# A change to a kernel

A Trainium2 kernel in raw Bass. Each change is traced through the code before it is run; then its result is given, and at the end why.

## The kernel

This version passes the check below. Parts that the changes do not touch are left out, as marked.

~~~python
from contextlib import ExitStack
import concourse.bass as bass
from concourse import mybir
ALU = mybir.AluOpType
ACT = mybir.ActivationFunctionType
BF16 = mybir.dt.bfloat16
F32 = mybir.dt.float32
I32 = mybir.dt.int32
F32R = mybir.dt.float32r
AX = mybir.AxisListType.X
P = 128
C = 128
B = 8
T = 2
H = 16
HD = 8
# ... lines 17 to 23 left out
PAD = 64
K_ID = 0
# ... lines 26 to 37 left out
K_END = K_LT + 128
R_LANE = 0
R_ROW = R_LANE + 128
R_TILE = R_ROW + 1
R_END = R_TILE + 2 * 16
def wait(eng, sem, value):
    if isinstance(value, int) and value <= 0:
        return
    eng.wait_ge(sem, value)
# ... lines 47 to 49 left out
    def __init__(self, eng, sem, start=0):
        self.eng, self.sem, self.n, self.it, self.per = eng, sem, start, None, 0
# ... lines 52 to 56 left out
        self.it, self.per, self.at = it, per, self.n
# ... lines 58 to 87 left out
    stats, mv = m["first_stats"], m["first_mv"]
    for t in range(T):
        last = nc.vector.bn_stats(stats[:, t, :], m["x"][:, t, :])
# ... lines 91 to 94 left out
        last = nc.vector.bn_aggr(mv[:, t, :], stats[:, t, :])
    last.then_inc(m["s_first_mv"], 1)
def first_rstd(nc, pool, m, i):
    mv, veps, rstd, shift = (m["first_" + n] for n in ("mv", "veps", "rstd", "shift"))
# ... lines 99 to 103 left out
    nc.gpsimd.tensor_tensor(rstd[:], veps[:, 0:T], m["mhalf"][:, 0:T], ALU.pow).then_inc(m["s_first_pool"], 1)
# ... lines 105 to 112 left out
    stats, mv = m["ff_stats"], m["ff_mv"]
    wait(dve, m["s_ff_rstd"], b)
    for t in range(T):
        last = nc.vector.bn_stats(stats[:, t, :], m["x"][:, T * b + t, :])
# ... lines 117 to 120 left out
        last = nc.vector.bn_aggr(mv[:, t, :], stats[:, t, :])
    last.then_inc(m["s_ff_mv"], 1)
def ff_rstd(nc, pool, m, b):
    mv, veps, rstd, shift = (m["ff_" + n] for n in ("mv", "veps", "rstd", "shift"))
# ... lines 125 to 130 left out
    nc.gpsimd.tensor_tensor(rstd[:, own], veps[:, 0:T], m["mhalf"][:, 0:T], ALU.pow).then_inc(m["s_ff_pow"], 1)
    pool.wait_ge(m["s_ff_pow"], b + 1)
    nc.gpsimd.tensor_tensor(shift[:, own], rstd[:, own], veps[:, T:2 * T], ALU.mult).then_inc(m["s_ff_rstd"], 1)
def setup(nc, io, m, loads):
    with ExitStack() as ctx:
        def sb(name, shape, dt=F32):
            return ctx.enter_context(nc.sbuf_tensor(name, shape, dt))
        def sem(name):
            return ctx.enter_context(nc.semaphore(name))
# ... lines 140 to 153 left out
        con, modT = m["con"], m["modT"]
        ident = con[:, K_ID:K_ID + 128]
# ... lines 156 to 238 left out
        def _(pe):
# ... lines 240 to 245 left out
            nc.tensor.transpose(ps[1][:, 0:128], m["wq0"][:], ident).then_inc(s_pe, 1)
            pe.wait_ge(s_dve, 2)
            for i in range(2):
# ... lines 249 to 253 left out
                if i == 0:
                    pe.wait_ge(s_dve, 3)
                    nc.tensor.matmul(ps[1][:, 128:160], wqT0[:], G[:].rearrange("p a h -> p (a h)"), start=True, stop=True)\
# ... lines 257 to 263 stand in the diff
    scale = float(HD) ** -0.5
    JOBS = [(0, "T", 1, 1), (0, "RT", -2, 0), (1, "KQ", 1, 0), (1, "R", -2, 1), (2, "LV", -1, 0), (2, "GA", 1, 1),
# ... lines 266 to 268 left out
    with ExitStack() as ctx:
        def sb(name, shape, dt=F32):
            return ctx.enter_context(nc.sbuf_tensor(f"a_{name}", shape, dt))
        def pb(name):
            return ctx.enter_context(nc.psum_tensor(f"a_{name}", [P, 512], F32))
        def sem(name):
            return ctx.enter_context(nc.semaphore(f"a_{name}"))
        stats, mv = sb("stats", [P, T, 6]), sb("mv", [P, T, 2])
        veps, rstd, negmean, shift = (sb(n, [P, T]) for n in ("veps", "rstd", "negmean", "shift"))
        xn = sb("xn", [P, T, C])
# ... lines 279 to 297 left out
        hT, GV, con, identb, modT, x = (m[k] for k in ["hT", "GV", "con", "identb", "modT", "x"])
        ident = con[:, K_ID:K_ID + 128]
        bankS = [pb(f"S{p}") for p in range(4)]
# ... lines 301 to 303 left out
        filled = {name: sem(f"{name}_filled") for name in NAMES}
        read = {name: sem(f"{name}_read") for name in NAMES}
        s_scores, s_shift, s_prob, s_tr, s_pT, s_pv, s_OL = [sem(n) for n in [
            "scores_ready", "shifted", "probs_ready", "probs_transposed", "pT_ready", "pv_done", "O_read"]]
        s_mv, s_xn, s_Kz, s_pool4, s_comb, s_rem, s_x = [sem(n) for n in [
            "stats_ready", "xn_ready", "keys_spread", "pooled_ready", "comb_ready", "latent_ready", "x_updated"]]
        s_lat, s_ones, s_placed, s_turned, s_taken = [sem(n) for n in [
            "latent_mask_ready", "ones_set", "values_placed", "later_weights_transposed", "later_weights_read"]]
        loads = m["loads"]
        block = ctx.enter_context(nc.Block())
        @block.sync
        def _(sp):
# ... lines 316 to 319 left out
            for a in range(2):
                at = (3 * a + 2) * B
# ... lines 322 to 336 left out
        def _(pool):
            link = m["pool_chain"] = Chain(pool, m["pool_chain"].sem, m["pool_chain"].n)
            link.per_pair = 2 * 6
            def normalise(b):
                pool.wait_ge(s_mv, b)
                wait(pool, filled["T"], b)
                settle(pool)
                nc.gpsimd.tensor_scalar_mul(negmean[:], mv[:, :, 0], -1.0)
                link(nc.gpsimd.tensor_scalar_add(veps[:], mv[:, :, 1], 1e-5))
                link(nc.gpsimd.tensor_tensor(rstd[:], veps[:], m["mhalf"][:, 0:T], ALU.pow))
                link(nc.gpsimd.tensor_tensor(shift[:], rstd[:], negmean[:], ALU.mult))
                link(nc.gpsimd.tensor_tensor(xn[:], x[:, bass.ds(T * b, T), :], rstd[:].unsqueeze(2).to_broadcast([P, T, C]), ALU.mult))
                nc.gpsimd.tensor_tensor(xn[:], xn[:], shift[:].unsqueeze(2).to_broadcast([P, T, C]), ALU.add).then_inc(s_xn, 1)
# ... lines 350 to 381 left out
            def combine(b):
# ... lines 383 to 386 left out
                nc.gpsimd.tensor_tensor(comb[:], local[:], remote[:], ALU.add).then_inc(s_comb, 1)
# ... lines 388 to 405 left out
            def slot(b, k, par):
                if k == 1 and has(b + 1, 0, B):
# ... lines 408 to 413 stand in the diff
                    normalise(b + 2)
                if k == 3 and isinstance(b, int) and b == -1:
                    constant_parts()
                    normalise(1)
                if k == 5 and has(b - 2, 0, B):
                    pool.wait_ge(read["Y"], b - 1)
                    xt = x[:, bass.ds(T * (b - 2), T), :]
                    nc.gpsimd.tensor_tensor(xt, xt, yg[:], ALU.add).then_inc(s_x, 1)
                if k == 5 and has(b + 1, 0, B):
                    place_values(b + 1, 1 - par)
            def prologue():
                nc.gpsimd.memset(yg[:], 0.0).then_inc(s_x, 1)
# ... lines 426 to 430 left out
        def _(dve):
            link = m["dve_chain"] = Chain(dve, m["dve_chain"].sem, m["dve_chain"].n)
            link.per_pair = 2 * (NU + 4)
            def stats_of(b):
                wait(dve, s_xn, b - 1)
                for t in range(T):
                    last = nc.vector.bn_stats(stats[:, t, :], x[:, T * b + t, :])
                link(last)
                settle(dve)
                for t in range(T):
                    last = nc.vector.bn_aggr(mv[:, t, :], stats[:, t, :])
                last.then_inc(s_mv, 1)
            def softmax_shift(n, b, k, r):
# ... lines 444 to 449 left out
                nc.vector.tensor_tensor(prob[:, r, :].rearrange("p (h k) -> p h k", h=8), s3,
                                        mx.unsqueeze(2).to_broadcast([P, 8, 64]), ALU.subtract).then_inc(s_shift, 1)
# ... lines 452 to 494 left out
            def gate_y(b):
                dve.wait_ge(filled["Y"], b + 1)
                dve.wait_ge(s_x, b + 1)
                nc.vector.tensor_tensor(yg[:], bank_of["Y"][:, 0:256].rearrange("p (t c) -> p t c", t=T),
                                        m["gates0"][:, 0, b, :].unsqueeze(1).to_broadcast([P, T, C]), ALU.mult).then_inc(read["Y"], 1)
            def slot(b, k, par):
# ... lines 501 to 504 left out
                if k == 2 and has(b, 0, B - 2):
                    stats_of(b + 2)
# ... lines 507 to 510 left out
                if k == 4 and has(b - 2, 0, B):
# ... lines 512 to 517 stand in the diff
                    nc.vector.tensor_copy(m["b1T"][:], bankO[:, 0:E * HC]).then_inc(s_taken, 1)
                if isinstance(b, int) and b == 1 and k == 5:
                    dve.wait_ge(loads["rows"], 16 * 3)
            def prologue():
                dve.wait_ge(loads["x"], 16)
                stats_of(1)
            run(dve, NU, slot, prologue, [link])
        @block.scalar
        def _(act):
            def evacuate(b, par, name):
                bank = bank_of[name]
                act.wait_ge(filled[name], b + 1)
                if name == "T":
                    wait(act, filled["V"], b)
                    wait(act, s_pool4, b)
                    last = nc.scalar.activation(hT[:, PAD:PAD + T * P], bank[:, 0:T * P], ACT.Identity,
                                                bias=modT[:, 0, 0, bass.ds(b, 1)], scale=modT[:, 0, 1, bass.ds(b, 1)])
                elif name == "KQ":
                    last = nc.scalar.copy(KQ[par][:].rearrange("p a k -> p (a k)"), bank[:])
                elif name == "GA":
                    last = nc.scalar.activation(GQT[par][0:64], bank[0:64, 0:256].rearrange("p (t q) -> p t q", t=T), ACT.Copy,
                                                scale=scale)
                elif name == "V":
# ... lines 541 to 544 left out
                    last = nc.scalar.activation(gz[par][:], v[:, :, C:C + 2 * H].rearrange("p t (a h) -> p a t h", a=2), ACT.Exp,
                                                scale=-1.0)
# ... lines 547 to 563 left out
            def slot(b, k, par):
# ... lines 565 to 568 left out
                if has(b, 0, B):
                    r = (NU * par + k) % 4
                    act.wait_ge(s_shift, NU * b + k + 1)
# ... lines 572 to 574 left out
                    wait(act, filled["LT"], b - 1)
                    nc.scalar.copy(OL[:], bankO[:]).then_inc(s_OL, 1)
# ... lines 577 to 582 stand in the diff
            def bank_free(b, i):
                own = [q for q in range(len(JOBS)) if JOBS[q][3] == JOBS[i][3]]
                if not isinstance(b, int):
# ... lines 586 to 593 left out
            def job(b, par, name):
                bank = bank_of[name]
                if name == "T":
                    first = isinstance(b, int) and b == 0
                    if not first:
                        pe.wait_ge(s_xn, b)
# ... lines 600 to 611 left out
                elif name == "LV":
                    pe.wait_ge(s_pT, NU * b + 6)
# ... lines 614 to 657 left out
            def scores(b, par):
                pe.wait_ge(s_Kz, b + 1)
                settle(pe)
                for t in range(T):
                    for j in range(J):
                        at = P * t + W * j
# ... lines 664 to 669 left out
            def latent_scores(b, t, par):
# ... lines 671 to 675 left out
                pe.wait_ge(s_shift, NU * b + t + 1)
                nc.tensor.matmul(bankS[t][:], GQT[par][:, t, :], GKm[par][:].rearrange("p h n -> p (h n)"), start=True, stop=True)\
                    .then_inc(s_scores, 1)
            def turn(n, r):
                pe.wait_ge(s_prob, n + 1)
                wait(pe, s_pT, n)
                for i in range(4):
                    last = nc.tensor.transpose(bankT[:, P * i:P * i + P], prob[:, r, P * i:P * i + P], ident)
                last.then_inc(s_tr, 1)
            def values(b, par):
                pe.wait_ge(s_pT, NU * b + 4)
                pe.wait_ge(s_placed, b + 1)
                wait(pe, s_OL, b)
                for g in range(2):
                    for t in range(T):
                        for j in range(J):
                            for c in range(4):
                                at = P * (2 * t + c % 2) + W * j
# ... lines 694 to 697 left out
            def slot(b, k, par):
# ... lines 699 to 709 left out
                for i, (at, name, db, _) in enumerate(JOBS):
# ... lines 711 to 713 left out
                    elif at == k and name != "LG" and has(b + db, 0, B):
                        bank_free(b, i)
                        job(b + db, (par + db) % 2, name)
                if k in (3, 4) and has(b + 1, 0, B):
# ... lines 718 to 723 stand in the diff
                        nc.tensor.transpose(bankT[:, 128 * i:128 * i + 128], m["wraw"][:, i, :], ident)
                    nc.tensor.transpose(bankO[:, 0:E * HC], m["b1row"][:], con[0:E * HC, 0:E * HC]).then_inc(s_turned, 1)
                    pe.wait_ge(s_taken, 1)
            run(pe, NU, slot, lambda: None)
def second_layer(nc, m, loads, out):
    W, KW, NU = 64, 128, 8
    VB = 32
# ... lines 731 to 733 left out
    with ExitStack() as ctx:
        def sb(name, shape, dt=F32):
            return ctx.enter_context(nc.sbuf_tensor(f"b_{name}", shape, dt))
        def pb(name):
            return ctx.enter_context(nc.psum_tensor(f"b_{name}", [P, 512], F32))
        def sem(name):
            return ctx.enter_context(nc.semaphore(f"b_{name}"))
        stats, mv = sb("stats", [P, T, 6]), sb("mv", [P, T, 2])
        veps, rstd, negmean, shift = (sb(n, [P, T]) for n in ("veps", "rstd", "negmean", "shift"))
        warm = sb("warm", [P, 2])
        xn = sb("xn", [P, T, C])
# ... lines 745 to 764 left out
        hT, con, identb, modT, x, rows = (m[k] for k in ["hT", "con", "identb", "modT", "x", "rows1"])
        wq, wk, wv, wo = (m["w1T"][:, i, :] for i in range(4))
        ident = con[:, K_ID:K_ID + 128]
        gu = ctx.enter_context(nc.psum_tensor("b_gu", [P, 4, 512], F32))
        bankS = [gu[:, p, :] for p in range(4)]
# ... lines 770 to 774 left out
        filled = {name: sem(f"{name}_filled") for name in NAMES}
        read = {name: sem(f"{name}_read") for name in NAMES}
        s_scores, s_shift, s_prob, s_tr, s_pT, s_pv, s_OL = [sem(n) for n in [
            "scores_ready", "shifted", "probs_ready", "probs_transposed", "pT_ready", "pv_done", "O_read"]]
        s_mv, s_xn, s_Kz, s_attended, s_ones = [sem(n) for n in [
            "stats_ready", "xn_ready", "keys_spread", "attended", "ones_set"]]
        s_wT, s_wTe, s_xT, s_xTe, s_gu, s_sg, s_u, s_uT, s_uTe, s_y, s_yg, s_x, s_fxn, s_h, s_out = [sem(n) for n in [
# ... lines 782 to 791 left out
        def _(pool):
            link = m["pool_chain"] = Chain(pool, m["pool_chain"].sem, m["pool_chain"].n)
            def normalise(b):
                pool.wait_ge(s_mv, b)
                wait(pool, filled["T"], b)
                settle(pool)
                nc.gpsimd.tensor_scalar_mul(negmean[:], mv[:, :, 0], -1.0)
                link(nc.gpsimd.tensor_scalar_add(veps[:], mv[:, :, 1], 1e-5))
                link(nc.gpsimd.tensor_tensor(rstd[:], veps[:], m["mhalf"][:, 0:T], ALU.pow))
                link(nc.gpsimd.tensor_tensor(shift[:], rstd[:], negmean[:], ALU.mult))
                settle(pool)
                link(nc.gpsimd.tensor_tensor(xn[:], x[:, bass.ds(T * b, T), :], rstd[:].unsqueeze(2).to_broadcast([P, T, C]), ALU.mult))
                nc.gpsimd.tensor_tensor(xn[:], xn[:], shift[:].unsqueeze(2).to_broadcast([P, T, C]), ALU.add).then_inc(s_xn, 1)
# ... lines 805 to 888 left out
            def stats_of(b):
                wait(dve, s_xn, b - 1)
                dve.wait_ge(m["s_mix"], b + 1)
                for t in range(T):
                    last = nc.vector.bn_stats(stats[:, t, :], x[:, T * b + t, :])
                link(last)
                settle(dve)
                for t in range(T):
                    last = nc.vector.bn_aggr(mv[:, t, :], stats[:, t, :])
                last.then_inc(s_mv, 1)
# ... lines 899 to 1012 left out
            def normalise(b):
                act.wait_ge(m["s_ff_rstd"], b + 1)
                wait(act, s_h, b)
                for t in range(T):
                    at = T * b + t
                    last = nc.scalar.activation(fxn[:, t, :], x[:, at, :], ACT.Identity, bias=m["ff_shift"][:, at:at + 1],
                                                scale=m["ff_rstd"][:, at:at + 1])
                last.then_inc(s_fxn, 1)
# ... lines 1021 to 1143 left out
            def turn(n, r):
                pe.wait_ge(s_prob, n + 1)
                wait(pe, s_pT, n)
                for i in range(4):
                    last = nc.tensor.transpose(bankT[:, P * i:P * i + P], prob[:, r, P * i:P * i + P], ident)
                last.then_inc(s_tr, 1)
# ... lines 1150 to 1274 left out
def build(nc, io, out):
    with ExitStack() as ctx:
        def sb(name, shape, dt=F32):
            return ctx.enter_context(nc.sbuf_tensor(name, shape, dt))
# ... lines 1279 to 1288 left out
            "hT": sb("hT", [P, PAD + T * P + PAD]), "mhalf": sb("mhalf", [P, 2]),
            "GV": [sb(f"GV{k}", [P, 4, 32]) for k in range(2)],
        }
        loads = {k: ctx.enter_context(nc.semaphore(f"ld_{k}")) for k in ["x", "ffn", "q", "rows", "w1", "mod", "fill"]}
        m["loads"] = loads
        for name, shape in [("stats", [P, T, 6]), ("mv", [P, T, 2]), ("veps", [P, 2 * T]), ("rstd", [P, T]), ("shift", [P, T]),
                            ("xn", [P, T, C])]:
            m["first_" + name] = sb("first_" + name, shape)
        for name, shape in [("stats", [P, T, 6]), ("mv", [P, T, 2]), ("veps", [P, 2 * T]), ("rstd", [P, B * T]), ("shift", [P, B * T])]:
            m["ff_" + name] = sb("ff_" + name, shape)
        for name in ["s_ff_stats", "s_ff_mv", "s_ff_veps", "s_ff_pow", "s_ff_rstd"]:
            m[name] = ctx.enter_context(nc.semaphore(name))
        for name in ["s_first_stats", "s_first_mv", "s_first_pool", "s_first_rstd"]:
            m[name] = ctx.enter_context(nc.semaphore(name))
        m["gidx"], m["place"] = sb("gidx", [P, 2, NM], I32), sb("place", [P, 2, T], I32)
        m["share"], m["pair_rows"], m["blend"] = sb("share", [P, 2, NM]), sb("pair_rows", [P, 2, T, C]), sb("blend", [P, T, C])
        for name in ["s_fetched", "s_cmb", "s_mix", "s_dve_chain", "s_pool_chain"]:
            m[name] = ctx.enter_context(nc.semaphore(name))
        m["route"] = sb("route", [P, R_END])
        m["h_dram"] = nc.dram_tensor("modulated_rows", (NM * P, C), F32, kind="Internal").ap()
        m["row_dram"] = nc.dram_tensor("expert_rows", (ROWS, C), F32, kind="Internal").ap()
        m["qw1"], m["qw2"] = Quantiser(nc, ctx, "qw1", 2 * 3 * C), Quantiser(nc, ctx, "qw2", FH)
# ... lines 1311 to 1325 stand in the diff
    wait(pool, m["s_cmb"], b)
    settle(pool)
# ... lines 1328 to 1334 left out
def combine_rows(nc, dve, link, m, b):
# ... lines 1336 to 1338 left out
        last = nc.vector.tensor_scalar(m["blend"][:, t, :], m["pair_rows"][:, 0, t, :], m["share"][:, 0, bass.ds(T * b + t, 1)], None,
                                       ALU.mult)
    link(last)
    for t in range(T):
        last = nc.vector.scalar_tensor_tensor(m["blend"][:, t, :], m["pair_rows"][:, 1, t, :],
                                              m["share"][:, 1, bass.ds(T * b + t, 1)], m["blend"][:, t, :], ALU.mult, ALU.add)
    last.then_inc(m["s_cmb"], 1)
def mix_rows(nc, pool, link, m, b):
    pool.wait_ge(m["s_cmb"], b + 1)
    settle(pool)
    link(nc.gpsimd.tensor_tensor(m["blend"][:], m["blend"][:], m["gates0"][:, 1, b, :].unsqueeze(1).to_broadcast([P, T, C]), ALU.mult))
# ... lines 1350 to 1356 stand in the diff
        def pb(name):
# ... lines 1358 to 1367 stand in the diff
        sel, own = sb("sel", [P, 2, NM, E]), sb("own", [P, 2, NM, E])
        took = sb("took", [P, NM, E], BF16)
        top, tot, best, second, first_at, second_at, both = (sb(n, [P, NM]) for n in (
            "top", "tot", "best", "second", "first_at", "second_at", "both"))
        pos, first, jump, at, half, lane = (sb(n, [P, 2, NM]) for n in ("pos", "first", "jump", "at", "half", "lane"))
        full, more, ends, diff = (sb(n, [P, E]) for n in ("full", "more", "ends", "diff"))
        upto, past = sb("upto", [P, E, E]), sb("past", [P, NT - E, E])
# ... lines 1375 to 1381 stand in the diff
        w2s = [sb(f"w2{k}", [P, HC, C]) for k in range(NW)]
        hid = [sb(f"hid{k}", [P, HC, SLOTS]) for k in range(2)]
        y_out = [sb(f"y{k}", [P, T, C]) for k in range(NW)]
        bankH = [pb(f"H{c}") for c in range(4)]
# ... lines 1386 to 1388 left out
        in_lane = hT[:].bitcast(BF16).rearrange("p (q l) -> p q l", l=P)
        named = xn[:].rearrange("p m c -> p (m c)").bitcast(BF16)[:, 0:2 * 2 * NM * HALVES].rearrange(
            "p (a q h) -> p a q h", a=2, h=HALVES)
# ... lines 1392 to 1400 stand in the diff
        s_out = [sem(f"y{k}_stored") for k in range(NW)]
        block = ctx.enter_context(nc.Block())
        @block.sync
        def _(sp):
            sp.dma_start(rows0[:].rearrange("p j b c -> p (j b) c"),
                         m["mod_dram"][3 * B:5 * B, :].unsqueeze(0).to_broadcast([P, 2 * B, C])).then_inc(loads["rows"], 16)
            sp.dma_start(b2b[:], io["L0_ffn_b2"].unsqueeze(0).to_broadcast([P, E, C])).then_inc(loads["rows"], 16)
            for i, n in enumerate(["w_gate", "w_up"]):
                sp.dma_start(m["wraw1"][:, i, 0:2, :], io["L1_ffn_" + n][0:256, :].rearrange("(k p) f -> p k f", p=P)).then_inc(loads["q"], 16)
                sp.dma_start(m["wraw1"][0:96, i, 2, :], io["L1_ffn_" + n][256:FH, :]).then_inc(loads["q"], 16)
            sp.dma_start(m["wraw2"][:], io["L1_ffn_w_down"]).then_inc(loads["q"], 16)
            for g in range(2):
                sp.wait_ge(s_hrow, g + 1)
                m0, m1 = GROUPS[g]
                sp.dma_start(m["h_dram"][P * m0:P * m1, :].rearrange("(m p) f -> p m f", p=P), hrow[:, m0:m1, :]).then_inc(loads["fill"], 16)
            sp.wait_ge(loads["fill"], 16 * 4)
            for j in range(NT):
                sp.wait_ge(s_ye, j + 1)
                sp.dma_start(m["row_dram"][SLOTS * j:SLOTS * j + SLOTS, :].rearrange("(t p) f -> p t f", p=P), y_out[j % NW][:])\
                    .then_inc(s_out[j % NW] if j < NT - NW else loads["fill"], 16)
# ... lines 1421 to 1446 stand in the diff
                link(nc.gpsimd.tensor_tensor(h4, x4, scale, ALU.mult))
                nc.gpsimd.tensor_tensor(h4, h4, shift, ALU.add).then_inc(s_hrow, 1)
            def fetch(j):
                wait(pool, s_turn, j - NX + 1)
                for t in range(T):
                    nc.gpsimd.indirect_dma_start(rows_in[j % NX][:, t, :], None, m["h_dram"],
# ... lines 1453 to 1460 stand in the diff
            pool.wait_ge(s_idx, 1)
            for j in range(NT):
# ... lines 1463 to 1472 left out
        @block.vector
        def _(dve):
# ... lines 1475 to 1492 stand in the diff
                l = lg[:, m0:m1, :]
                dve.wait_ge(s_pre, g + 1)
                link(v.tensor_tensor(l, bank_lg[g][:, 0:E * (m1 - m0)].rearrange("p (m e) -> p m e", e=E),
                                     m["bg"][:].unsqueeze(1).to_broadcast(n), ALU.add))
                link(v.tensor_reduce(top[:, m0:m1], l, AX, ALU.max))
                v.tensor_tensor(l, l, top[:, m0:m1].unsqueeze(2).to_broadcast(n), ALU.subtract).then_inc(s_sub, 1)
            def choose(g):
                m0, m1 = GROUPS[g]
                n = [P, m1 - m0, E]
                def part(a):
                    return a[:, m0:m1, :]
                def col(a):
                    return a[:, m0:m1]
# ... lines 1506 to 1512 stand in the diff
                link(v.tensor_reduce(col(best), part(prb), AX, ALU.max))
# ... lines 1514 to 1516 left out
                link(v.tensor_tensor(sel[:, 0, m0:m1, :], rank, wide(first_at), ALU.is_equal))
                link(v.scalar_tensor_tensor(part(rest), sel[:, 0, m0:m1, :], -2.0, part(prb), ALU.mult, ALU.add))
# ... lines 1519 to 1523 left out
                v.tensor_tensor(part(took), sel[:, 0, m0:m1, :], sel[:, 1, m0:m1, :], ALU.add).then_inc(s_took, 1)
            def positions(g):
                m0, m1 = GROUPS[g]
                n = [P, m1 - m0, E]
                dve.wait_ge(s_pre, g + 3)
# ... lines 1529 to 1535 left out
            def table():
                counts = bankY[0][:, 0:E]
                dve.wait_ge(s_pre, 5)
# ... lines 1539 to 1551 left out
            def listing():
# ... lines 1553 to 1556 left out
                v.tensor_tensor(in_half[:], lane_b[:, 0:HALVES].unsqueeze(1).to_broadcast(n),
                                half_b[:].rearrange("p k m -> p (k m)").unsqueeze(2).to_broadcast(n), ALU.is_equal).then_inc(s_half, 1)
                link(v.scalar_tensor_tensor(lane[:], half_b[:], -float(P), at[:], ALU.mult, ALU.add))
                for mt in range(NM):
                    for k in range(2):
                        v.tensor_scalar(in_lane[:, NM * k + mt, :], lane_b[:], lane[:, k, mt:mt + 1], None,
                                        ALU.is_equal).then_inc(s_lane, 1)
            def tokens():
                dve.wait_ge(s_pre, 6)
                link(v.tensor_copy(token[:], bankY[1][:, 0:HALVES]))
                link(v.scalar_tensor_tensor(token[:], bankY[1][:, HALVES:2 * HALVES], float(P), token[:], ALU.mult, ALU.add))
                v.tensor_copy(token_i[:], token[:]).then_inc(s_idx, 1)
            def later_experts():
# ... lines 1570 to 1575 left out
                v.tensor_copy(expert_i[:], expert[:]).then_inc(s_idx, 1)
# ... lines 1577 to 1584 left out
            def split_rows(j):
# ... lines 1586 to 1589 left out
                v.tensor_tensor(hTs[j % 2][1][:], half, hTs[j % 2][0][:].bitcast(F32), ALU.subtract).then_inc(s_split, 1)
            def low_weights(j, e):
                dve.wait_ge(s_w1h, j + 1)
                v.tensor_tensor(w1s[j % NW][1][:], m["w1"][:, bass.ds(e, 1), :].rearrange("p a n -> p (a n)"),
                                w1s[j % NW][0][:].bitcast(F32), ALU.subtract).then_inc(s_w1l, 1)
# ... lines 1595 to 1598 left out
            def read_y(j, e):
                wait(dve, s_out[j % NW], 16 * (j // NW))
# ... lines 1601 to 1613 stand in the diff
            choose(1)
            positions(0)
# ... lines 1616 to 1621 left out
            dve.wait_ge(s_idx, 2)
# ... lines 1623 to 1651 left out
                    dve.wait_ge(m["s_mix"], 1)
                    first_stats(nc, dve, m, 1)
# ... lines 1654 to 1660 stand in the diff
                own_m = slice(*GROUPS[g])
                act.wait_ge(s_sub, g + 1)
                nc.scalar.activation(ex[:, own_m, :], lg[:, own_m, :], ACT.Exp).then_inc(s_act, 1)
# ... lines 1664 to 1668 left out
            def gelu(j, e):
                wait(act, s_y, j - 1)
                for c in range(HC):
                    act.wait_ge(s_hid, 2 * j + c // 2 + 1)
                    nc.scalar.activation(hid[j % 2][:, c, :], bankH[2 * (j % 2) + c // 2][:, SLOTS * (c % 2):SLOTS * (c % 2) + SLOTS],
                                         ACT.Gelu_apprx_tanh, bias=m["b1T"][:, bass.ds(e * HC + c, 1)]).then_inc(s_gelu, 1)
            def names():
                act.wait_ge(s_half, 1)
                act.wait_ge(s_hrow, 2)
                nc.scalar.activation(named[:, 0], in_half[:], ACT.Identity, bias=route[:, R_TILE:R_TILE + 1],
                                     scale=route[:, R_ROW:R_ROW + 1]).then_inc(s_act, 1)
# ... lines 1680 to 1693 stand in the diff
                high_weights(j, held_e[j])
            names()
            act.wait_ge(s_idx, 2)
# ... lines 1697 to 1699 left out
                    held_e[j + NW] = expert_of(j + NW)
                    high_weights(j + NW, held_e[j + NW])
# ... lines 1702 to 1716 stand in the diff
                last.then_inc(s_pre, 1)
            def counts(g):
                m0, m1 = GROUPS[g]
                n = m1 - m0
                out = bank_pre[g]
                for mt in range(m0):
                    nc.tensor.matmul(out[:, 0:E * n], onesb[:], took[:, mt, :].unsqueeze(1).to_broadcast([P, n, E]),
                                     start=mt == 0, stop=False)
                pe.wait_ge(s_took, g + 1)
                nc.tensor.matmul(out[:, 0:E * n], trib[:], took[:, m0:m1, :].rearrange("p m e -> p (m e)"), start=g == 0, stop=False)
                for mt in range(n - 1):
                    last = nc.tensor.matmul(out[:, E * (mt + 1):E * n], onesb[:],
                                            took[:, m0 + mt, :].unsqueeze(1).to_broadcast([P, n - 1 - mt, E]), start=False,
                                            stop=mt == n - 2)
                last.then_inc(s_pre, 1)
                if m1 == NM:
                    for mt in range(NM):
                        last = nc.tensor.matmul(bankY[0][:, 0:E], onesb[:], took[:, mt, :], start=mt == 0, stop=mt == NM - 1)
# ... lines 1735 to 1741 stand in the diff
                        last = nc.tensor.matmul(bankY[1][:, 0:2 * HALVES], in_lane[:, q, :], named[:, :, q, :], start=q == 0,
                                                stop=q == 2 * NM - 1)
                last.then_inc(s_pre, 1)
# ... lines 1745 to 1760 left out
            def output(j):
# ... lines 1762 to 1764 left out
                for t in range(T):
                    for c in range(HC):
                        last = nc.tensor.matmul(bankY[j % 2][:, C * t:C * t + C], hid[j % 2][:, c, P * t:P * t + P],
                                                m["w2"][:, HC * j + c, :] if j < E else w2s[j % NW][:, c, :], start=c == 0,
# ... lines 1769 to 1777 stand in the diff
            for j in range(2):
                turn_rows(j)
# ... lines 1780 to 1789 left out
class Steps:
    def __init__(self, eng, sem, per_pair):
        self.eng, self.sem, self.n, self.it, self.per, self.per_pair = eng, sem, 0, None, 0, per_pair
    def mark(self, ins):
        ins.then_inc(self.sem, 1)
        self.n += 1
    def meet(self):
        self.eng.wait_ge(self.sem, self.n if self.it is None else self.it * self.per + self.n)
    enter, leave = Chain.enter, Chain.leave
class Quantiser:
    STEPS = 7
    def __init__(self, nc, ctx, name, n):
        def sb(s, shape):
            return ctx.enter_context(nc.sbuf_tensor(f"{name}_{s}", shape, F32))
# ... lines 1804 to 1806 left out
        self.scaled, self.rounded, self.done, self.chain = (ctx.enter_context(nc.semaphore(f"{name}_{s}"))
# ... lines 1808 to 1872 left out
def kernel(**inputs):
# ... lines 1874 to 1877 left out
    arrays, io = {}, {}
    for name in _INS:
        a = np.ascontiguousarray(inputs[name])
        arrays[f"in_{name}"] = a
        io[name] = nc.dram_tensor(f"in_{name}", a.shape, mybir.dt.from_np(a.dtype), kind="ExternalInput").ap()
    arrays["constants"] = constants(np)
    io["constants"] = nc.dram_tensor("constants", (P, K_END), F32, kind="ExternalInput").ap()
    arrays["lanes"] = lanes(np)
    io["lanes"] = nc.dram_tensor("lanes", (P, R_END), F32, kind="ExternalInput").ap()
# ... lines 1887 to 1890 left out
~~~

## The check

Each version is built for the chip and then run in the instruction-level simulator with its race detector on. The run must end, and the outputs must be finite and agree with the reference within bounds. A version can fail by a data race, a semaphore race, a deadlock, NaN or inf, wrong values, a read of memory that it has not written, or a refusal by the build. The simulator fills memory that was never written with NaN and refuses most reads of bytes that still belong to an earlier tile.

## Change 1, to the kernel above

~~~diff
--- before.py
+++ after.py
@@ -257,7 +257,49 @@
                         .then_inc(s_pe, 1)
             pe.wait_ge(m["s_dve_chain"], 7)
             nc.tensor.transpose(ps[4][0:2 * 6 * B, 0:C], modT[:].rearrange("p l j b -> p (l j b)"), ident).then_inc(s_pe, 1)
-def attention0(nc, io, m):
+ROUTE_ACT = 4
+ROUTE_ORDER = [0, 4, 5, 1, 2, 3]
+ROUTE_BANK = {0: 3, 4: 2, 5: 2, 1: 0, 2: 1, 3: 1}
+ROUTE_FULL = {0: 1, 4: 3, 5: 3, 1: 4, 2: 6, 3: 6}
+def route_stats(nc, dve, s_x, rt, b):
+    dve.wait_ge(s_x, b + 2)
+    for mt in range(T * b, T * b + T):
+        nc.vector.bn_stats(rt["stats"][:, mt, :], rt["x"][:, mt, :]).then_inc(rt["s_stats"], 1)
+def route_moments(nc, dve, link, rt, g):
+    dve.wait_ge(rt["s_stats"], GROUPS[g][1])
+    for mt in range(*GROUPS[g]):
+        last = nc.vector.bn_aggr(rt["mv"][:, mt, :], rt["stats"][:, mt, :])
+    last.then_inc(rt["s_mv"], 1)
+def route_rstd(nc, pool, link, m, rt, g):
+    m0, m1 = GROUPS[g]
+    mv, veps, rstd, shift = (rt[n] for n in ("mv", "veps", "rstd", "shift"))
+    pool.wait_ge(rt["s_mv"], 1 + 2 * g)
+    nc.gpsimd.tensor_scalar_mul(shift[:, m0:m1], mv[:, m0:m1, 0], -1.0)
+    link(nc.gpsimd.tensor_scalar_add(veps[:, m0:m1], mv[:, m0:m1, 1], 1e-5))
+    link(nc.gpsimd.tensor_tensor(rstd[:, m0:m1], veps[:, m0:m1], m["mhalf"][:, 0:1].to_broadcast([P, m1 - m0]), ALU.pow))
+    nc.gpsimd.tensor_tensor(shift[:, m0:m1], shift[:, m0:m1], rstd[:, m0:m1], ALU.mult).then_inc(rt["s_rstd"], 1)
+def route_norm(nc, act, m, rt, b):
+    act.wait_ge(rt["s_rstd"], 1 if T * b < GROUPS[0][1] else 2)
+    for mt in range(T * b, T * b + T):
+        last = nc.scalar.activation(rt["xn"][:, mt, :], rt["x"][:, mt, :], ACT.Identity, bias=rt["shift"][:, mt:mt + 1],
+                                    scale=rt["rstd"][:, mt:mt + 1])
+    last.then_inc(rt["s_xn"], 1)
+def route_turn(nc, pe, rt, i, banks, ident):
+    b = ROUTE_ORDER[i]
+    if b < ROUTE_ACT:
+        pe.wait_ge(rt["s_xn"], b + 1)
+    else:
+        pe.wait_ge(rt["s_mv"], 2)
+    for t in range(T):
+        at = SLOTS * (b % 2) + P * t
+        last = nc.tensor.transpose(banks[ROUTE_BANK[b]][:, at:at + P], rt["xn"][:, T * b + t, :], ident)
+    last.then_inc(rt["s_T"], 1)
+def route_features(nc, dve, m, rt, i, banks):
+    b = ROUTE_ORDER[i]
+    dve.wait_ge(rt["s_T"], ROUTE_FULL[b])
+    nc.vector.tensor_scalar(rt["hT"][:, SLOTS * b:SLOTS * b + SLOTS], banks[ROUTE_BANK[b]][:, SLOTS * (b % 2):SLOTS * (b % 2) + SLOTS],
+                            m["modT"][:, 0, 4, b:b + 1], m["modT"][:, 0, 3, b:b + 1], ALU.mult, ALU.add)
+def attention0(nc, io, m, rt):
     W, KW, NU = 32, 64, 6
     J = P // W
     VB = 32
@@ -408,6 +450,8 @@
                     pool_of(b + 1)
                 if k == 1 and has(b - 2, 0, B):
                     combine(b - 2)
+                if k == 2 and isinstance(b, int) and b == B:
+                    route_rstd(nc, pool, link, m, rt, 0)
                 if k == 2 and has(b + 1, 0, B):
                     spread_keys(b + 1, 1 - par)
                 if k == 3 and has(b, 0, B - 2):
@@ -512,6 +556,20 @@
                     gate_y(b - 2)
                 if k == 5 and has(b + 1, 0, B):
                     latents(b + 1, 1 - par)
+                if isinstance(b, int) and b == B - 1 and 0 < k < NU:
+                    route_stats(nc, dve, s_x, rt, k - 1)
+                if isinstance(b, int) and b == B and k == 0:
+                    route_stats(nc, dve, s_x, rt, NU - 1)
+                    route_moments(nc, dve, link, rt, 0)
+                if isinstance(b, int) and b == B and k == NU - 1:
+                    dve.wait_ge(rt["s_rstd"], 1)
+                    for mt in range(2 * ROUTE_ACT, GROUPS[0][1]):
+                        last = nc.vector.tensor_scalar(rt["xn"][:, mt, :], x[:, mt, :], rt["mv"][:, mt, 0:1], rt["rstd"][:, mt:mt + 1],
+                                                       ALU.subtract, ALU.mult)
+                    last.then_inc(rt["s_mv"], 1)
+                if isinstance(b, int) and b == B + 1 and k in (1, 4):
+                    for i in range(*((0, 5) if k == 1 else (5, 6))):
+                        route_features(nc, dve, m, rt, i, bankS)
                 if isinstance(b, int) and b == 0 and k == 1:
                     dve.wait_ge(s_turned, 1)
                     nc.vector.tensor_copy(m["w1T"][:], bankT[:].rearrange("p (w f) -> p w f", w=4))
@@ -577,6 +635,11 @@
                 for at, name, db, _ in JOBS:
                     if at == k and has(b + db, 0, B) and name not in ("R", "LT", "LG", "Y"):
                         evacuate(b + db, (par + db) % 2, name)
+                if isinstance(b, int) and b == B and k == NU - 1:
+                    route_norm(nc, act, m, rt, 0)
+                if isinstance(b, int) and b == B + 1 and k == 0:
+                    for i in range(1, ROUTE_ACT):
+                        route_norm(nc, act, m, rt, i)
             run(act, NU, slot, lambda: None)
         @block.tensor
         def _(pe):
@@ -718,6 +781,11 @@
                     mask_bank(b + 1, k - 1, NU * b + k)
                 if k == 5 and has(b + 1, 0, B):
                     mask_bank(b + 1, 0, NU * b + 5)
+                if isinstance(b, int) and b == B + 1 and k in (0, 2, 3):
+                    if k == 0:
+                        pe.wait_ge(s_shift, NU * B)
+                    for i in range(*{0: (0, 1), 2: (1, 5), 3: (5, 6)}[k]):
+                        route_turn(nc, pe, rt, i, bankS, ident)
                 if isinstance(b, int) and b == 0 and k == 1:
                     pe.wait_ge(loads["w1"], 16 * 5)
                     for i in range(4):
@@ -1311,15 +1379,22 @@
         m["wq"], m["wdq"] = sb("wq", [P, 2 * 3 * C]), sb("wdq", [P, FH])
         m["mod_dram"] = nc.dram_tensor("modulation", (2 * 6 * B, C), F32, kind="Internal").ap()
         setup(nc, io, m, loads)
-        attention0(nc, io, m)
-        experts(nc, io, m, loads)
+        with ExitStack() as held:
+            rt = {"x": m["x"]}
+            for name, shape in [("stats", [P, NM, 6]), ("mv", [P, NM, 2]), ("veps", [P, NM]), ("rstd", [P, NM]), ("shift", [P, NM]),
+                                ("xn", [P, NM, C]), ("hT", [P, NM * P])]:
+                rt[name] = held.enter_context(nc.sbuf_tensor(f"r_{name}", shape, F32))
+            for name in ["s_stats", "s_mv", "s_rstd", "s_xn", "s_T"]:
+                rt[name] = held.enter_context(nc.semaphore(f"r_{name}"))
+            attention0(nc, io, m, rt)
+            experts(nc, io, m, loads, rt)
         second_layer(nc, m, loads, out)
 NT = 23
 NM = B * T
 SLOTS = 2 * P
 ROWS = NT * SLOTS
 HALVES = 2 * NT
-GROUPS = [(0, NM // 2), (NM // 2, NM)]
+GROUPS = [(0, 12), (12, NM)]
 MAGIC = 1.5 * 2.0 ** 23
 PRODUCTS = [(0, 1), (1, 0), (0, 0)]
 def gather_rows(nc, pool, link, m, b):
@@ -1350,7 +1425,7 @@
     settle(pool)
     xt = m["x"][:, bass.ds(T * b, T), :]
     nc.gpsimd.tensor_tensor(xt, xt, m["blend"][:], ALU.add).then_inc(m["s_mix"], 1)
-def experts(nc, io, m, loads):
+def experts(nc, io, m, loads, rt):
     with ExitStack() as ctx:
         def sb(name, shape, dt=F32):
             return ctx.enter_context(nc.sbuf_tensor(f"e_{name}", shape, dt))
@@ -1358,10 +1433,8 @@
             return ctx.enter_context(nc.psum_tensor(f"e_{name}", [P, 512], F32))
         def sem(name):
             return ctx.enter_context(nc.semaphore(f"e_{name}"))
-        stats, mv, veps, rstd = sb("stats", [P, NM, 6]), sb("mv", [P, NM, 2]), sb("veps", [P, NM]), sb("rstd", [P, NM])
-        xn, hrow = sb("xn", [P, NM, C]), sb("hrow", [P, NM, C])
+        xn, hT, hrow = rt["xn"], rt["hT"], sb("hrow", [P, NM, C])
         rows0, b2b = sb("rows0", [P, 2, B, C]), sb("b2b", [P, E, C])
-        hT = sb("hT", [P, NM * P])
         trib, onesb = sb("trib", [P, P], BF16), sb("onesb", [P, P], BF16)
         lg, ex, prb, rest = (sb(n, [P, NM, E]) for n in ("lg", "ex", "prb", "rest"))
         hit, mark, hit2, mark2 = (sb(n, [P, NM, E]) for n in ("hit", "mark", "hit2", "mark2"))
@@ -1375,7 +1448,7 @@
         expert, expert_i = sb("expert", [P, NT - E]), sb("expert_i", [P, NT - E], I32)
         in_half, token, token_i = sb("in_half", [P, 2 * NM, HALVES], BF16), sb("token", [P, HALVES]), sb("token_i", [P, HALVES], I32)
         NX, NW = 4, 3
-        shift, half_b, lane_b = sb("shift", [P, NM]), sb("half_b", [P, 2, NM], BF16), sb("lane_b", [P, P], BF16)
+        half_b, lane_b = sb("half_b", [P, 2, NM], BF16), sb("lane_b", [P, P], BF16)
         rows_in = [sb(f"rows_in{k}", [P, T, C]) for k in range(NX)]
         hTs = [[sb(f"hT{k}{part}", [P, SLOTS], F32R) for part in "hl"] for k in range(2)]
         w1s = [[sb(f"w1{part}{k}", [P, HC * P], F32R) for part in "hl"] for k in range(NW)]
@@ -1392,9 +1465,9 @@
         x, con, modT, route = m["x"], m["con"], m["modT"], m["route"]
         ident = con[:, K_ID:K_ID + 128]
         rev = con[:, K_REV:K_REV + E]
-        s_mv, s_rstd, s_xn, s_T, s_act, s_sub, s_took, s_pre, s_idx, s_hrow, s_half, s_lane = [sem(n) for n in [
-            "stats_ready", "rstd_ready", "xn_ready", "x_turned", "xn_then_features_then_exp_then_names_ready", "shifted", "choice_ready",
-            "logits_then_counts_then_list_ready", "tokens_then_experts_ready", "rows_modulated", "halves_ready", "lanes_ready"]]
+        s_act, s_sub, s_took, s_pre, s_idx, s_hrow, s_half, s_lane = [sem(n) for n in [
+            "exp_features_exp_then_names_ready", "shifted", "choice_ready", "logits_then_counts_then_list_ready",
+            "tokens_then_experts_ready", "rows_modulated", "halves_ready", "lanes_ready"]]
         s_turn, s_split, s_w1h, s_w1l, s_w2, s_hid, s_gelu, s_y, s_ye = [sem(n) for n in [
             "tile_turned", "tile_split", "w1_high", "w1_split", "w2_ready", "hidden_ready", "gelu_done", "y_ready", "y_read"]]
         s_in = [sem(f"rows_in{k}_loaded") for k in range(NX)]
@@ -1421,26 +1494,12 @@
         @block.gpsimd
         def _(pool):
             link = m["pool_chain"] = Chain(pool, m["pool_chain"].sem, m["pool_chain"].n)
-            def rstd_of(g):
-                own_m = slice(*GROUPS[g])
-                pool.wait_ge(s_mv, g + 1)
-                link(nc.gpsimd.tensor_scalar_add(veps[:, own_m], mv[:, own_m, 1], 1e-5))
-                if g == 1:
-                    link(nc.gpsimd.tensor_scalar_mul(shift[:, own_m], mv[:, own_m, 0], -1.0))
-                power = nc.gpsimd.tensor_tensor(rstd[:, own_m], veps[:, own_m],
-                                                m["mhalf"][:, 0:1].to_broadcast([P, GROUPS[g][1] - GROUPS[g][0]]), ALU.pow)
-                if g == 1:
-                    link(power)
-                    nc.gpsimd.tensor_tensor(shift[:, own_m], shift[:, own_m], rstd[:, own_m], ALU.mult).then_inc(s_rstd, 1)
-                else:
-                    power.then_inc(s_rstd, 1)
             def modulate(g):
                 m0, m1 = GROUPS[g]
                 if g == 0:
-                    pool.wait_ge(s_xn, 1)
                     pool.wait_ge(loads["rows"], 16 * 5)
                 else:
-                    pool.wait_ge(s_act, 1)
+                    pool.wait_ge(rt["s_xn"], ROUTE_ACT + 2)
                 n = [P, (m1 - m0) // T, T, C]
                 scale, shift = (rows0[:, i, m0 // T:m1 // T, :].unsqueeze(2).to_broadcast(n) for i in (1, 0))
                 h4, x4 = (a[:, m0:m1, :].rearrange("p (b t) c -> p b t c", t=T) for a in (hrow, xn))
@@ -1453,8 +1512,7 @@
                                                  bass.IndirectOffsetOnAxis(token_i[:, 2 * j + t:2 * j + t + 1], 0),
                                                  bounds_check=NM * P - 1, oob_is_err=False).then_inc(s_in[j % NX], 16)
             pool.wait_ge(loads["rows"], 16 * 3)
-            for g in range(2):
-                rstd_of(g)
+            route_rstd(nc, pool, link, m, rt, 1)
             for g in range(2):
                 modulate(g)
             pool.wait_ge(loads["fill"], 16 * 4)
@@ -1475,18 +1533,6 @@
             link = m["dve_chain"] = Chain(dve, m["dve_chain"].sem, m["dve_chain"].n)
             chain_w1, chain_w2 = Steps(dve, m["qw1"].chain, 0), Steps(dve, m["qw2"].chain, 0)
             v = nc.vector
-            def stats_of(g):
-                for mt in range(*GROUPS[g]):
-                    last = v.bn_stats(stats[:, mt, :], x[:, mt, :])
-                link(last)
-                for mt in range(*GROUPS[g]):
-                    last = v.bn_aggr(mv[:, mt, :], stats[:, mt, :])
-                last.then_inc(s_mv, 1)
-            def normalise():
-                dve.wait_ge(s_rstd, 1)
-                for mt in range(*GROUPS[0]):
-                    last = v.tensor_scalar(xn[:, mt, :], x[:, mt, :], mv[:, mt, 0:1], rstd[:, mt:mt + 1], ALU.subtract, ALU.mult)
-                last.then_inc(s_xn, 1)
             def logits(g):
                 m0, m1 = GROUPS[g]
                 n = [P, m1 - m0, E]
@@ -1506,7 +1552,7 @@
                 def wide(a):
                     return a[:, m0:m1].unsqueeze(2).to_broadcast(n)
                 rank = rev.unsqueeze(1).to_broadcast(n)
-                dve.wait_ge(s_act, 1 + B + g + 1)
+                dve.wait_ge(s_act, (1, 4)[g])
                 link(v.tensor_reduce(col(tot), part(ex), AX, ALU.add))
                 link(v.reciprocal(col(tot), col(tot)))
                 link(v.tensor_tensor(part(prb), part(ex), wide(tot), ALU.mult))
@@ -1601,13 +1647,13 @@
                 dve.wait_ge(s_y, j + 1)
                 v.tensor_tensor(y_out[j % NW][:], bankY[j % 2][:, 0:T * C].rearrange("p (t c) -> p t c", t=T),
                                 b2b[:, bass.ds(e, 1), :].to_broadcast([P, T, C]), ALU.add).then_inc(s_ye, 1)
-            stats_of(0)
-            stats_of(1)
+            for mt in range(*GROUPS[1]):
+                v.bn_stats(rt["stats"][:, mt, :], x[:, mt, :]).then_inc(rt["s_stats"], 1)
+            route_moments(nc, dve, link, rt, 1)
             v.tensor_copy(trib[:], con[:, K_LT:K_LT + P])
             v.memset(onesb[:], 1.0)
             dve.wait_ge(loads["ffn"], 16 * 5)
             link(v.tensor_copy(lane_b[:], route[:, R_LANE:R_LANE + P]))
-            normalise()
             logits(0)
             choose(0)
             logits(1)
@@ -1654,7 +1700,7 @@
         @block.scalar
         def _(act):
             def features(b):
-                act.wait_ge(s_T, b // 2 + 1)
+                act.wait_ge(rt["s_T"], b + 1)
                 nc.scalar.activation(hT[:, SLOTS * b:SLOTS * b + SLOTS], bankH[b // 2][:, SLOTS * (b % 2):SLOTS * (b % 2) + SLOTS],
                                      ACT.Identity, bias=modT[:, 0, 3, b:b + 1], scale=modT[:, 0, 4, b:b + 1]).then_inc(s_act, 1)
             def exponent(g):
@@ -1680,14 +1726,12 @@
                 by_tile, of = (a.rearrange("p (k m) h -> p k m h", k=2) for a in (named[:, 1], in_half[:]))
                 for mt in range(NM):
                     nc.scalar.activation(by_tile[:, :, mt, :], of[:, :, mt, :], ACT.Copy, scale=float(mt)).then_inc(s_act, 1)
-            act.wait_ge(s_rstd, 2)
-            for mt in range(*GROUPS[1]):
-                last = nc.scalar.activation(xn[:, mt, :], x[:, mt, :], ACT.Identity, bias=shift[:, mt:mt + 1], scale=rstd[:, mt:mt + 1])
-            last.then_inc(s_act, 1)
-            for b in range(B):
+            route_norm(nc, act, m, rt, B - 2)
+            exponent(0)
+            route_norm(nc, act, m, rt, B - 1)
+            for b in range(B - 2, B):
                 features(b)
-            for g in range(2):
-                exponent(g)
+            exponent(1)
             held_e = {}
             for j in range(NW):
                 held_e[j] = expert_of(j)
@@ -1702,15 +1746,15 @@
             first_norm(nc, act, m, 1)
         @block.tensor
         def _(pe):
-            def turn(g):
-                pe.wait_ge(*((s_xn, 1) if g == 0 else (s_act, 1)))
-                for mt in range(*GROUPS[g]):
-                    last = nc.tensor.transpose(bankH[mt // 4][:, P * (mt % 4):P * (mt % 4) + P], xn[:, mt, :], ident)
-                    if mt % 4 == 3:
-                        last.then_inc(s_T, 1)
+            def turn(b):
+                pe.wait_ge(rt["s_xn"], b - 1)
+                for t in range(T):
+                    at = SLOTS * (b % 2) + P * t
+                    last = nc.tensor.transpose(bankH[b // 2][:, at:at + P], xn[:, T * b + t, :], ident)
+                last.then_inc(rt["s_T"], 1)
             def logits(g):
                 m0, m1 = GROUPS[g]
-                pe.wait_ge(s_act, 1 + m1 // T)
+                wait(pe, s_act, (0, 3)[g])
                 for mt in range(m0, m1):
                     last = nc.tensor.matmul(bank_lg[g][:, E * (mt - m0):E * (mt - m0) + E], hT[:, P * mt:P * mt + P], m["wg"][:],
                                             start=True, stop=True)
@@ -1735,7 +1779,7 @@
                     last.then_inc(s_pre, 1)
             def listing():
                 for mt in range(NM):
-                    pe.wait_ge(s_act, 1 + B + 2 + 1 + mt + 1)
+                    pe.wait_ge(s_act, 4 + 1 + mt + 1)
                     for k in range(2):
                         q = NM * k + mt
                         pe.wait_ge(s_lane, 2 * mt + k + 1)
@@ -1769,9 +1813,10 @@
                                                 stop=c == HC - 1)
                 last.then_inc(s_y, 1)
             pe.wait_ge(loads["ffn"], 16 * 5)
-            for g in range(2):
-                turn(g)
-                logits(g)
+            logits(0)
+            for b in range(B - 2, B):
+                turn(b)
+            logits(1)
             for g in range(2):
                 counts(g)
             listing()
~~~

### Trace

1. Hunks in order.
 - Top: helpers `route_stats/moments/rstd/norm/turn/features`; buffers in `rt`, semaphores `s_stats, s_mv, s_rstd, s_xn, s_T`.
 - Pool slot: `route_rstd(...,0)` at b=8, k=2.
 - DVE slot: stats at b=7 k=1..5 and b=8 k=0; group-0 moments; xn tiles 8..11 at b=8 k=5; features at b=9 k=1 and k=4.
 - ACT slot: `route_norm` 0 at b=8 k=5, then 1..3 at b=9 k=0.
 - PE slot: transposes into `bankS` at b=9 k=0, 2, 3.
 - `build`: `rt` tensors and semaphores held over attention0 and experts; `GROUPS` becomes (0,12),(12,16).
 - `experts`: local stats, xn, hT and semaphores go; Pool does group 1; DVE does group-1 stats; `s_act` is renumbered; ACT `features` and PE `turn` handle b=6, 7 only, in `bankH[3]`.

2. `s_stats`: `bn_stats(...).then_inc(rt["s_stats"], 1)` runs twice per batch. Batches 0..4 at b=7 and 5 at b=8 give 12; `dve.wait_ge(rt["s_stats"], GROUPS[0][1])` wants 12. Experts adds tiles 12..15, giving 16, which is `GROUPS[1][1]`. Is b=7 an int? `run` is left out. `has(b, 0, B - 2)` changes truth at b=6 and `has(b - 2, 0, B)` at b=2, which suggests a uniform loop body inside 2..5; the printed lines do not settle it.

3. Is x final when read? `memset(yg)` gives `s_x`=1 and the add of batch c gives c+2; `dve.wait_ge(s_x, b + 2)` matches. Batch 4 is added at Pool b=6 k=5, before DVE b=7 k=5 needs 6. Batch 5 is added at Pool b=7 k=5, waiting `read["Y"]` 6 from `gate_y(5)` at DVE b=7 k=4, earlier than the stats at b=8 k=0. No cycle.

4. `s_mv`: group-0 moments make 1, the DVE xn block makes 2, group-1 moments make 3. `pool.wait_ge(rt["s_mv"], 1 + 2 * g)` asks 1 and 3; PE asks 2 for batches 4 and 5. All increments are from DVE. Pool `shift`, `veps`, `rstd` are chained by `link`: the last product follows the linked pow, and `shift`'s first write precedes two linked steps. The printed lines do not show `link`'s body.

5. `s_rstd` is 1 at Pool b=8 k=2. DVE at b=8 k=5 and ACT wait for it. For batch 6, `T * 6 = 12 < 12` is false, so 2 is required, from experts. `s_xn` goes 1, then 4 in attention0, then 5 and 6; `modulate(1)` wants `ROUTE_ACT + 2` = 6. These agree.

6. PE in attention0: i=0 is batch 0 into `bankS[3]`, after `s_shift` 48 = 6*8, the last shift of batch 7, whose subtract follows its reduction. Batches 4, 5 take bank 2 columns 0..255 and 256..511; batch 1 takes bank 0 columns 256..511; batches 2, 3 share bank 1. `ROUTE_FULL` gives 1, 3, 3, 4, 6, 6, so a DVE read of a shared bank waits until both halves are transposed. Nothing later in the printed slot writes `bankS`. This part keeps PE writes and DVE reads of a bank apart.

7. Can DVE at b=9 k=1 hang? Its fifth feature (batch 2) waits `s_T` 6, posted by PE at k=3. PE must pass its b=9 jobs at k=1..3, some waiting on Pool's `combine(7)` at k=1, which wants the remote part. The DVE lines that produce it are among those left out; they stand above the insertion, so a k=1 copy precedes the wait, while a k=2 copy would not. The ACT norms 1..3 at k=0 need only `s_rstd`, after that slot's evacuations. No cycle is shown by the printed lines.

8. Operands: `tensor_scalar` on DVE reads one PSUM tensor with two [P,1] F32 scalars and writes SBUF; legal. Pool touches SBUF only. About 17 KB per partition moves forward into attention0; its total cannot be formed.

9. `s_act` in experts: `exponent(0)` makes 1, `features(6)` 2, `features(7)` 3, `exponent(1)` 4, `names` first 5, then 6 onward. `choose` waits (1, 4), PE `logits(1)` waits 3, `listing` waits 4+1+mt+1 = 6 for mt=0. All fit. `logits(0)` has no wait and reads hT columns from the earlier block. The printed `features` hunk and old `stats_of(1)`, which read x from that block without a wait, imply a join between blocks, but the join itself is not printed.

10. The `bankH` handoff. Old code: `turn` incremented `s_T` at `mt % 4 == 3`, after four tiles, a whole bank, and `features` waited `b // 2 + 1`. New code increments after two tiles. For b=6: `bankH[3]`, at = 0 and 128. For b=7: `bankH[3]` again, at = 256 and 384. `features(6)` waits `rt["s_T"]` 7, which `turn(6)` alone supplies (6 carried in, plus 1).

11. Question: does anything hold `turn(7)` off while `features(6)` reads? `turn(7)` waits only `pe.wait_ge(rt["s_xn"], 6)`. That is posted by `route_norm(7)`, the ACT instruction group directly before `features(6)`. PE then needs no ACT result until `logits(1)`. In the other direction, ACT needs only `s_T` 7, and `turn(6)` needs only `s_xn` 5, which comes before `exponent(0)`. So when `route_norm(7)` finishes, `features(6)` may read `bankH[3]` columns 0..255 while PE writes columns 256..511 of the same bank, all four quadrants.

12. Do disjoint columns save it? The Trainium skill's PSUM page states that any two of the three engines on one bank and quadrant at once collide, disjoint columns included, and that the rule for guarding is bank by quadrant. Thus no. `features(7)` is safe, since it waits 8, after `turn(7)`. The timing is also close: the release of one is the neighbour of the other.

13. Remaining: `logits(1)` after `s_act` 3 reads hT columns of 6 and 7, complete. The `counts` lists with `GROUPS` 12 and 4 give n=12 and 4; E*n width stays within a bank only for E up to 42, and E is not printed.

14. Forecast: steps 2, 7 and 8 leave only hidden-line doubts, while steps 10 to 12 give an unordered PE write and ACT read in `bankH[3]`, near in time on the ordinary schedule. Expected first failure is a data race as a PSUM bank conflict between `turn(7)` and `features(6)`.

Verdict before the run: it fails with a data race (chance of passing: 12 in 100).

### Result

The version failed with a data race.

~~~text
PsumBankConflict: PSUM bank conflict (core 0): PE WRITE(e_H3) and the earlier Activation READ(e_H3) both use PSUM bank 3, partitions 0-31, and nothing orders them: the earlier instruction is Activation instruction #193 and engine PE is only synchronized with Activation instructions through #192.
Prior Instruction I-4254 : ACT Activation wait:S[r_s_T]>=7 out=[dt.float32@r_hT_set+1536:[[2048, 128], [1, 256]]] in=[dt.float32@e_H3_set:[[512, 128], [1, 256]], dt.float32@modT_set+30:[[96, 128], [1, 1]], dt.float32@modT_set+38:[[96, 128], [1, 1]], 0] func=ActivationFunctionType.Identity  update:S[e_exp_features_exp_then_names_ready]++1
Current Instruction I-5134 :  PE Matmult wait:S[r_s_xn]>=6 out=[dt.float32@e_H3_set+256:[[512, 128], [1, 128]]] in=[dt.float32@con_set:[[1092, 128], [1, 128]], dt.float32@r_xn_set+1792:[[2048, 128], [1, 128]]] start_tensor_calc=True stop_tensor_calc=True is_transpose=True tile_size=(128, 128) tile_position=(0, 0) 
~~~

## Trying a fix

Steps 10 to 12 found it: I-5134 is `turn(7)` writing e_H3+256, released by r_s_xn 6; I-4254, ACT #193, is `features(6)` reading e_H3, released by r_s_T 7. Both `features` calls must wait for both transposes, so the read takes the count `B`.

~~~diff
--- before.py
+++ after.py
@@ -1701,5 +1701,5 @@
         def _(act):
             def features(b):
-                act.wait_ge(rt["s_T"], b + 1)
+                act.wait_ge(rt["s_T"], B)
                 nc.scalar.activation(hT[:, SLOTS * b:SLOTS * b + SLOTS], bankH[b // 2][:, SLOTS * (b % 2):SLOTS * (b % 2) + SLOTS],
                                      ACT.Identity, bias=modT[:, 0, 3, b:b + 1], scale=modT[:, 0, 4, b:b + 1]).then_inc(s_act, 1)
~~~

Count 8 is posted by `turn(7)` after every write into `bankH[3]`, so no PE write of that bank remains beside either ACT read. No cycle arises: `turn(7)` needs only `s_xn` 6, posted by `route_norm(7)` before `features(6)`. `logits(1)` still waits for `s_act` 3, after both reads. What remains is a fault further on that the first one hid, such as the widths of `counts` or the aliases of `bank_lg` and `bank_pre`, which are left out. Chance of passing: 80 in 100.

The patched version passed the check.

The pass confirms that the wait for 8 orders `turn(7)` before `features(6)`, and that the check finds no later fault; nothing ran on a chip. It is a cure. It gives up `features(6)` starting before `turn(7)` ends. By the printed lines, making `turn(7)` wait for `s_act` 2 would also order the two; that was not run. The forecast's "after every write into `bankH[3]`" is too wide: `gelu` reads that bank for odd `j`, so hidden products are written there later. Those writes stand behind PE's wait for `s_act` 3 in `logits(1)`, after both `features` reads.

## Why change 1 failed

The rule that decides the case is on the PSUM page of the Trainium skill: two engines must not touch one PSUM bank and quadrant at once, disjoint columns included.

The passing kernel also put two batches in a bank, but incremented `s_T` only at `mt % 4 == 3`, after the whole bank, and `features` waited for `b // 2 + 1`.

A chip could give wrong results: the skill page gives `PSUM_COLLISION`, status 1004 and wrong data if the accesses overlap in time.

The trace in hindsight. Steps 10 to 12 decided it, and they hold. Step 9 slips in naming the `features` hunk beside `stats_of(1)` as a reader of `x`: `features` reads `bankH` after a wait, so of the two only `stats_of(1)` supports the join between blocks. Step 2 guessed from `has(...)` that `b` is an int at 7, since `run` is left out. Step 7's cycle check leaned on left-out DVE lines for the remote part, step 6's "subtract follows its reduction" on a left-out line, and step 9's join between blocks is not printed. The patched version's pass settles those doubts for the simulator, along with the `s_act` renumbering, the `s_xn` and `s_T` counts, the space question of step 8 and the `E` width of step 13.

To carry over. When a completion signal that covered a whole PSUM bank is split into one per half, check whether the reader of the first half can run while TensorE writes the second; disjoint columns of one bank do not separate two engines that touch the same quadrant of it.
